# A change to a kernel

A Trainium2 kernel in raw Bass. Each change is traced through the code before it is run; then its result is given, and at the end why.

## The inputs

From the reference program:

~~~python
kernel_name = 'mk_vit_tower_d1_tok_img768_r4_6ebbcb'
~~~

The reference program's inputs, by name, type and shape:

~~~text
x: float32 [32, 3, 96, 96]
L0_tok_W: float32 [192, 768]
L0_tok_b: float32 [192]
L0_attn_w_norm1: float32 [192]
L0_attn_W_in: float32 [384, 192]
L0_attn_W_gate: float32 [384, 192]
L0_attn_W_xproj: float32 [128, 384]
L0_attn_W_dt: float32 [384, 96]
L0_attn_b_dt: float32 [384]
L0_attn_A_log: float32 [384, 16]
L0_attn_D_skip: float32 [384]
L0_attn_W_out: float32 [192, 384]
L0_attn_w_ffn_norm: float32 [192]
L0_attn_W_up: float32 [512, 192]
L0_attn_W_gate_ffn: float32 [512, 192]
L0_attn_W_down: float32 [192, 512]
L0_ffn_scale: float32 [192]
L0_ffn_gate_w: float32 [16, 192]
L0_ffn_gate_b: float32 [16]
L0_ffn_w1: float32 [16, 192, 384]
L0_ffn_b1: float32 [16, 384]
L0_ffn_w2: float32 [16, 192, 192]
L0_ffn_b2: float32 [16, 192]
~~~

## The kernel

This version passes the check below. Parts that the changes do not touch are left out, as marked.

~~~python
from contextlib import ExitStack
import numpy as np
import concourse.bass as bass
import concourse.mybir as mybir
F32 = mybir.dt.float32
F32R = mybir.dt.float32r
ALU = mybir.AluOpType
ACT = mybir.ActivationFunctionType
AX = mybir.AxisListType
P = 128
IMAGES, TOKENS_PER_IMAGE = 32, 36
CHUNK_IMAGES = 8
CHUNKS = IMAGES // CHUNK_IMAGES
T = CHUNK_IMAGES * TOKENS_PER_IMAGE
PATCH_DIM, HIDDEN, INNER, STATES, DT_RANK, FFN_DIM = 768, 192, 384, 16, 96, 512
REST = HIDDEN - P
EXPERTS, TOP_K, EXPERT_DIM = 16, 4, 192
KP = PATCH_DIM // P
NJ = INNER // P
# ... lines 20 to 22 left out
PAIRS = EXPERTS // 2
UNITS = 3 * PAIRS
PAIR_COLS = 6 * P
LIMIT, ALPHA = 7.0, 1.702
PAD_LOGIT = -3.0e38
MIX_ROWS = 32 + EXPERTS
DOWNS = 3 * (UNITS // 2)
CUTS = (4, 7, 7, 7, 7)
NC = len(CUTS)
TOKENS = tuple(n * TOKENS_PER_IMAGE for n in CUTS)
BEGIN = tuple(sum(TOKENS[:c]) for c in range(NC))
TM = max(TOKENS)
HM = TM // 2
# ... lines 36 to 39 left out
FILL_SLOTS, A_SLOTS, STATE_SLOTS, READ_SLOTS = 2, 3, 3, 3
# ... lines 41 to 51 left out
        self.sem, self.per_cut, self.unit = semaphore, per_cut, unit
    def at(self, cut, k):
        return (cut * self.per_cut + k) * self.unit
def stored_pieces(c):
    out, at, end = [], BEGIN[c], BEGIN[c] + TOKENS[c]
    while at < end:
        chunk, first = divmod(at, T)
        n = min(T - first, end - at)
        out.append((at - BEGIN[c], chunk, first, n))
# ... lines 61 to 66 left out
def before_scan():
# ... lines 68 to 73 left out
    turns += [[("xproj", 0), ("dt_in", 0)], [("bc_copy", 0), ("bc_high", 0)],
              [("bc_low", 0), ("delta", 0), ("delta_abs", 0)], [("delta_max", 0)], [("delta", 1), ("delta_abs", 1)],
              [("delta_max", 1), ("delta_exp", 0), ("factor", 0)]]
    for k in range(FACTORS):
        turns.append([("poly", k)] + ([("factor", k + 1)] if k + 1 < FACTORS else []))
    return turns + [[("log1p", 0), ("drive", 0)]]
def c_turns():
    return [[("c_spread", p), ("c_copy", p)] for p in range(C_PAIRS)]
def after_scan():
    turns = [[("outproj", 0)], [("outproj", 1)], [("y1_add", 0), ("square2", 0)], [("variance2", 0)],
             [("roots2", 0), ("power2", 0)], [("diagonal2", 0)], [("spread2", 0)], [("scale2", 0)]]
    for k in range(NF):
        turns += [[("ffn_up", k), ("ffn_tanh", k)], [("ffn_product", k)]]
    return turns + [[("down", 0)], [("down", 1)], [("h1", 0)], [("mean3", 0)], [("center3", 0), ("square3", 0)],
                    [("variance3", 0)], [("roots3", 0), ("power3", 0)], [("diagonal3", 0)], [("spread3", 0)],
                    [("scale3", 0), ("t_high", 0)], [("t_low", 0)]]
def expert_turns():
    unit_turns = []
# ... lines 92 to 102 stand in the diff
    out, downs, ready = [], 0, []
    for n, turn in enumerate(turns):
        out.append(list(turn))
        for step, un in turn:
            if step == "x_scale" and un % 2:
                ready += [(n + 2, 3 * (un // 2) + k) for k in range(3)]
        room = 2 if len(ready) > 3 else 1
        while ready and room and ready[0][0] <= n:
            out[-1].append(("x_down", ready.pop(0)[1]))
            downs += 1
            room -= 1
    while ready:
        out.append([("x_down", ready.pop(0)[1])])
        downs += 1
    assert downs == DOWNS
    return out + [[("x_finish", 0)]]
def of_cut(c, turns):
    return [[(c, *step) for step in turn] for turn in turns]
def schedule():
    out = []
    splits = [(0, "split_w1", n) for n in range(2 * PAIRS)]
    before, after, experts = [], [], []
# ... lines 125 to 128 left out
    def follow():
# ... lines 130 to 132 left out
        if step == "scale3":
            expert(len(experts))
        out.extend(after.pop(0))
        if step == "t_low":
# ... lines 137 to 150 left out
    for c in range(NC):
        if c + 1 < NC:
            before += of_cut(c + 1, before_scan() + c_turns())
        for i in range(SCAN_STEPS):
# ... lines 155 to 165 left out
            for half in range(2):
                if half:
                    out += [(c, "advance", i), (c, "read", i)]
# ... lines 169 to 179 left out
    last = NC - 1
    out += [(last, "collect", SCAN_STEPS - 2), (last, "collect", SCAN_STEPS - 1), (last, "y", NJ - 1)]
    after += of_cut(last, after_scan())
# ... lines 183 to 190 left out
def vit_tower(nc, patches, embed_w, in_w, in_w_rest, xproj_w, dt_w, out_w, ffn_w, ffn_w_rest,
# ... lines 192 to 195 left out
    with ExitStack() as ctx:
        def sb(name, shape, dt=F32):
            return ctx.enter_context(nc.sbuf_tensor(name, shape, dt))
        def bank(name, n=1):
            return ctx.enter_context(nc.psum_tensor(name, [P, n, 512], F32))
        def signal(name, per_cut, unit=1):
            return Signal(ctx.enter_context(nc.semaphore(name)), per_cut, unit)
# ... lines 203 to 214 left out
        w2 = sb("w2", [P, UNITS, HIDDEN])
# ... lines 216 to 226 left out
        at, first = {}, 0
        for name, n in (("embed_b", 2), ("norm1", 2), ("norm2", 2), ("norm3", 2), ("dt_b", NJ),
                        ("skip", NJ), ("b1_gate", UNITS), ("b1_linear", UNITS)):
            at[name] = first
            first += n
        def col(name, k):
            return vec[:, at[name] + k:at[name] + k + 1]
        h0s = sb("h0s", [P, 3, 2, TM])
        y1s = sb("y1s", [P, 3, 2, TM])
        zs = sb("zs", [P, 2, NJ, TM])
        dts = sb("dts", [P, 2, NJ, TM])
        us = sb("us", [P, 2, NJ, TM])
        bc_parts = sb("bc_parts", [P, 2, TM], F32R)
        c_all = sb("c_all", [P, STATES, TM])
        x_patch = sb("x_patch", [P, KP, TM])
        centered = sb("centered", [P, 2, TM])
        squares = sb("squares", [P, 2, TM])
# ... lines 244 to 246 left out
        dt_in = sb("dt_in", [DT_RANK, TM])
        bc = sb("bc", [32, TM])
        sp_exp = sb("sp_exp", [P, NJ, TM])
        factors = sb("factors", [P, FACTOR_SLOTS, NJ, TM])
        gate_tanh = factors[:, 0, 0, :]
        a_bar = sb("a_bar", [P, A_SLOTS, 2 * TM])
        state = sb("state", [P, STATE_SLOTS, 2 * TM])
        read = sb("read", [P, READ_SLOTS, 2 * TM])
        decay_rows = read[0:NJ * GROUPS_PER_BLOCK, 0, 0:P]
        y = sb("y", [P, NJ, TM])
        squares2 = sb("squares2", [P, 2, TM])
# ... lines 258 to 260 left out
        ffn = sb("ffn", [P, NF, TM])
        ffn_tanhs = sb("ffn_tanhs", [P, TM])
        ffn_gate = sb("ffn_gate", [P, TM])
        centered3 = ffn[:, 0:2, :]
        t_in = sb("t_in", [P, 2, TM])
        t_high = sb("t_high", [P, 2, TM], F32R)
        t_low = sb("t_low", [P, 2, TM], F32R)
        base = sb("base", [P, 2, TM])
        logits = sb("logits", [HM, ROW_TILES, EXPERTS + 4])
        replaced = sb("replaced", [HM, ROW_TILES, EXPERTS + 4])
        top8 = sb("top8", [HM, ROW_TILES, 8])
        top4 = sb("top4", [HM, ROW_TILES, 8])
        route = sb("route", [HM, ROW_TILES, EXPERTS])
        chosen = sb("chosen", [HM, ROW_TILES, EXPERTS])
        route_sum = sb("route_sum", [HM, 2, ROW_TILES])
        mix_w = sb("mix_w", [P, TM])
        mix_half = sb("mix_half", [EXPERTS, TM])
        route_rows = sb("route_rows", [P, ROUTE_SLOTS, TM])
        hid = sb("hid", [P, HID_TILES, TM])
# ... lines 280 to 291 stand in the diff
        post = bank("post")[:, 0, :]
        gate_up = bank("gate_up")[:, 0, :]
        linear_up = bank("linear_up")[:, 0, :]
        sums = bank("sums")[:, 0, :]
        mix_rows = [nc.dram_tensor(f"mix_rows{k}", [EXPERTS, TM], F32).ap() for k in range(2)]
        w1_store = nc.dram_tensor("w1_store", [PAIRS, P, 3, PAIR_COLS], F32).ap()
        first_tiles = [signal(f"first_tiles{n}", 0) for n in range(EMBED_PARTS)]
        load_embed = signal("load_embed", 0)
        load_ssm = signal("load_ssm", 0)
        decay_turned = signal("decay_turned", 0)
        load_decay = signal("load_decay", 0)
        load_late = signal("load_late", 0)
        constants = signal("constants", 0)
        rows_zeroed = signal("rows_zeroed", 0)
        in_halved = signal("in_halved", 0)
        bias_raised = signal("bias_raised", 0)
        picks_rounded = signal("picks_rounded", 0)
        decay_exp = signal("decay_exp", 0)
# ... lines 310 to 363 left out
        pe_down = signal("pe_down", 1)
        y2_added = signal("y2_added", 1)
        h1_ready = signal("h1_ready", 1)
        pe_mean3 = signal("pe_mean3", 1)
        is_centered3 = signal("is_centered3", 1)
        base_scaled = signal("base_scaled", 1)
        base_ready = signal("base_ready", 1)
        t_ready = signal("t_ready", 2)
        t_high_ready = signal("t_high_ready", 1)
        t_low_ready = signal("t_low_ready", 1)
        pe_logits = signal("pe_logits", 1)
        route_steps = signal("route_steps", 10)
        route_exp = signal("route_exp", 1)
        pe_mix = signal("pe_mix", 1)
        mix_copied = signal("mix_copied", 1)
        mix_halved = signal("mix_halved", 1)
        mix_kept = signal("mix_kept", 1, 16)
        route_in = [signal(f"route_in{k}", UNITS // ROUTE_SLOTS, 32) for k in range(ROUTE_SLOTS)]
# ... lines 382 to 390 stand in the diff
        glu_ready = signal("glu_ready", UNITS)
        hid_ready = signal("hid_ready", UNITS)
        pe_hid = signal("pe_hid", UNITS // 2)
        result_part = signal("result_part", 3)
        stored = signal("stored", 0)
        block = ctx.enter_context(nc.Block())
        def run(steps):
            for c, step, i in ORDER:
                if step in steps:
                    steps[step](c, i)
        raw_decay = result[:, 2 * P:2 * P + NJ * GROUPS_PER_BLOCK]
        raw_state = result[0:64, 0:2 * P].rearrange("p (k n) -> p k n", k=2)
        def tok(c):
            return TOKENS[c]
        def half(bank_, c, k):
            return bank_[:, k * tok(c):(k + 1) * tok(c)]
        def both(bank_, c):
            return bank_[:, 0:2 * tok(c)].rearrange("p (k t) -> p k t", k=2)
# ... lines 409 to 430 left out
        def _(sp):
# ... lines 432 to 434 left out
            def load_raw(n):
                e, part = divmod(n, 2)
                sp.dma_start(w1_raw[:, n % 3, :, :], expert_w1[e][:, :, part * HALF:(part + 1) * HALF])\
# ... lines 438 to 468 left out
            def x_linear(c, un):
                e = un // 3
                if un % 3 == 2 and (e + 2 < PAIRS or c + 1 < NC):
                    sp.wait_ge(pe_linear.sem, pe_linear.at(c, un + 1))
# ... lines 473 to 480 left out
            def x_scale(c, un):
                if un + ROUTE_SLOTS < UNITS:
                    sp.wait_ge(hid_ready.sem, hid_ready.at(c, un + 1))
                    load_route(c, un + ROUTE_SLOTS)
            def x_finish(c, _):
# ... lines 486 to 489 left out
                for a, chunk, f, n in stored_pieces(c):
                    sp.dma_start(out_rest[chunk][:, f:f + n], result[0:REST, TM + a:TM + a + n])\
# ... lines 492 to 510 left out
            run({"split_w1": split_w1, "embedded": embedded_, "x_start": x_start, "x_scale": x_scale,
# ... lines 512 to 515 left out
        def _(pe):
            def mm(out, lhsT, rhs, start, stop, shared=False):
                return nc.tensor.matmul(out, lhsT, rhs, start=start, stop=stop, skip_group_check=shared)
            def embed(c, part):
# ... lines 520 to 524 left out
                for k in (2 * part, 2 * part + 1):
                    for m in range(2):
                        last = mm(half(pre, c, m), w_embed[:, k, m * P:(m + 1) * P], x_patch[:, k, 0:tok(c)],
                                  k == 0 and m == 0, k == KP - 1, True)
                if part == EMBED_PARTS - 1:
                    last.then_inc(pe_embed.sem, 1)
# ... lines 531 to 542 left out
            def token_means(bank_, x, c, done):
                h = tok(c) // 2
                for i in range(ROW_TILES):
                    o = bank_[0:h, i:i + 1]
                    mm(o, x[:, 0, h * i:h * (i + 1)], mean_ones[:, 0:1], True, False)
                    last = mm(o, x[:, 1, h * i:h * (i + 1)], mean_rest[:, 0:1], False, True)
                last.then_inc(done.sem, 1)
# ... lines 550 to 572 left out
            def xproj(c, _):
                pe.wait_ge(z_ready.sem, z_ready.at(c, NJ))
                for j in range(NJ):
                    last = mm(half(pre, c, 0), w_xproj[:, j, :], zs[:, c % 2, j, 0:tok(c)], j == 0, j == NJ - 1)
                last.then_inc(pe_xproj.sem, 1)
            def delta(c, part):
# ... lines 579 to 583 left out
                for j in ((0, 1) if part == 0 else (2,)):
                    last = mm(half(pre, c, j % 2), w_dt[:, j * P:(j + 1) * P], dt_in[:, 0:tok(c)], True, True)
                last.then_inc(pe_dt.sem, 1)
# ... lines 587 to 589 left out
            def c_spread(c, p):
# ... lines 591 to 597 left out
                for k in range(2):
                    last = pick(half(pre, c, k), 1, 2 * p + k, c)
                last.then_inc(pe_c.sem, 1)
            def fill(c, i):
# ... lines 602 to 607 left out
                for k in range(2):
                    last = pick(half(fills[:, i % FILL_SLOTS, :], c, k), 0, 2 * i % STATES + k, c)
                last.then_inc(pe_b.sem, 1)
            def collect(c, i):
# ... lines 612 to 615 left out
                for k in range(2):
                    last = mm(half(y_sum, c, 0), ident[:, :], half(read[:, i % READ_SLOTS, :], c, k),
                              r == 0 and k == 0, r == STEPS_PER_BLOCK - 1 and k == 1)
                last.then_inc(pe_y.sem, 1)
            def outproj(c, m):
# ... lines 621 to 626 left out
                for j in range(NJ):
                    last = mm(half(post, c, m), w_out[:, j, m * P:(m + 1) * P], y[:, j, 0:tok(c)],
                              j == 0, j == NJ - 1)
                if m:
                    last.then_inc(pe_out.sem, 1)
# ... lines 632 to 644 left out
            def down(c, m):
                if m == 0:
                    pe.wait_ge(ffn_ready.sem, ffn_ready.at(c, NF))
                for k in range(NF):
                    last = mm(half(post, c, m), w_down[:, k, m * P:(m + 1) * P], ffn[:, k, 0:tok(c)],
                              k == 0, k == NF - 1)
                if m:
                    last.then_inc(pe_down.sem, 1)
            def mean3(c, _):
                pe.wait_ge(h1_ready.sem, h1_ready.at(c, 1))
                feature_mean(half(post, c, 0), h0s[:, c % 3], c, pe_mean3)
            def variance3(c, _):
                pe.wait_ge(squared2.sem, squared2.at(c, 2))
                token_means(post, squares2, c, pe_var2)
            def spread3(c, _):
                pe.wait_ge(root_spread2.sem, root_spread2.at(c, 2))
                spread_roots(post, diag_2, 2, c, pe_root2)
            def x_logits(c, _):
                if not c:
                    pe.wait_ge(bias_raised.sem, 1)
                else:
                    pe.wait_ge(gate_min.sem, gate_min.at(c - 1, UNITS))
                pe.wait_ge(t_ready.sem, t_ready.at(c, 2))
                h = tok(c) // 2
                for i in range(ROW_TILES):
                    o = gate_up[0:h, EXPERTS * i:EXPERTS * (i + 1)]
                    mm(o, t_in[:, 0, h * i:h * (i + 1)], w_router[:, :], True, False)
                    last = mm(o, t_in[:, 1, h * i:h * (i + 1)], w_router_rest[:, :], False, True)
# ... lines 673 to 679 stand in the diff
                    last = nc.tensor.transpose(linear_up[0:EXPERTS, h * i:h * (i + 1)], route[0:h, i, :],
                                               ident[0:h, 0:h])
                last.then_inc(pe_mix.sem, 1)
            def x_start(c, _):
                pe.wait_ge(mix_copied.sem, mix_copied.at(c, 1))
                if not c:
                    pe.wait_ge(constants.sem, 1)
                else:
                    pe.wait_ge(result_part.sem, result_part.at(c - 1, 3))
                for m in range(2):
                    mm(half(sums, c, m), b2[:, m * P:(m + 1) * P], mix_w[:, 0:tok(c)], m == 0, False, True)
            def experts_up(bank_, e, first, c):
                cols = slice(first, first + P)
                o = half(bank_, c, 0)
                w = w1[:, e % 2, :, cols]
                high, low = t_high[:, :, 0:tok(c)], t_low[:, :, 0:tok(c)]
                mm(o, w[:, 0, :], high[:, 0, :], True, False)
                mm(o, w[:, 1, :], high[:, 0, :], False, False)
                mm(o, w[:, 0, :], low[:, 0, :], False, False)
                mm(o, w[:, 2, :], high[:, 1, :], False, False)
                return mm(o, w[:, 2, :], low[:, 1, :], False, True)
            def x_gate(c, un):
                e, k = divmod(un, 3)
                if k == 0:
                    pe.wait_ge(w1_in[e % 2].sem, w1_in[e % 2].at(c, e // 2 + 1))
                if un:
                    pe.wait_ge(gate_min.sem, gate_min.at(c, un))
                else:
                    pe.wait_ge(route_steps.sem, route_steps.at(c, 1))
                    pe.wait_ge(t_high_ready.sem, t_high_ready.at(c, 1))
                    pe.wait_ge(t_low_ready.sem, t_low_ready.at(c, 1))
                experts_up(gate_up, e, 2 * k * P, c).then_inc(pe_gate.sem, 1)
# ... lines 712 to 718 stand in the diff
            def x_down(c, n):
                two, part = divmod(n, 3)
                first = 2 * two
                last_pair = two == UNITS // 2 - 1
                if part == 0:
                    pe.wait_ge(hid_ready.sem, hid_ready.at(c, first + 2))
                if part < 2:
                    un = first + part
                    mm(half(sums, c, 0), w2[:, un, 0:P], hid[:, un % HID_TILES, 0:tok(c)], False,
                       un == UNITS - 1, True)
                else:
                    for k in range(2):
                        last = mm(half(sums, c, 1)[k * REST:(k + 1) * REST, :], w2[:, first + k, P:HIDDEN],
                                  hid[:, (first + k) % HID_TILES, 0:tok(c)], False, last_pair, True)
                    last.then_inc(pe_hid.sem, 1)
            run({"embed": embed, "mean": mean, "variance": variance, "spread": spread, "inproj": inproj,
                 "xproj": xproj, "delta": delta, "c_spread": c_spread, "fill": fill, "collect": collect,
                 "outproj": outproj, "variance2": variance2, "spread2": spread2, "ffn_up": ffn_up, "down": down,
# ... lines 737 to 739 left out
        def _(act):
            def activate(out, in_, func, **kw):
                return nc.scalar.activation(out, in_, func, **kw)
            def embedded_(c, _):
# ... lines 744 to 746 left out
                for m in range(2):
                    activate(h0s[:, c % 3, m, 0:tok(c)], half(pre, c, m), ACT.Identity, bias=col("embed_b", m))\
                        .then_inc(embedded.sem, 1)
            def square(c, _):
                act.wait_ge(is_centered.sem, is_centered.at(c, 1))
                activate(squares[:, :, 0:tok(c)], centered[:, :, 0:tok(c)], ACT.Square).then_inc(squared.sem, 1)
                if not c:
                    act.wait_ge(decay_turned.sem, 1)
                    activate(decay_rows[:, :], post[0:NJ * GROUPS_PER_BLOCK, 0:P], ACT.Exp).then_inc(decay_exp.sem, 1)
            def gate(c, j):
                act.wait_ge(pe_in.sem, pe_in.at(c, j + 1))
                activate(gate_tanh[:, 0:tok(c)], half(pre, c, 1), ACT.Tanh, scale=0.5).then_inc(tanh_ready.sem, 1)
            def dt_in_copy(c, _):
                act.wait_ge(pe_xproj.sem, pe_xproj.at(c, 1))
                activate(dt_in[:, 0:tok(c)], half(pre, c, 0)[0:DT_RANK], ACT.Copy).then_inc(dt_in_ready.sem, 1)
            def bc_high(c, _):
# ... lines 763 to 765 left out
                activate(bc_parts[0:32, c % 2, 0:tok(c)], bc[:, 0:tok(c)], ACT.Copy).then_inc(bc_high_done.sem, 1)
            def delta_abs(c, part):
                act.wait_ge(pe_dt.sem, pe_dt.at(c, part + 1))
                for j in ((0, 1) if part == 0 else (2,)):
                    activate(sp_exp[:, j, 0:tok(c)], half(pre, c, j % 2), ACT.Abs, bias=col("dt_b", j))\
                        .then_inc(v_abs.sem, 1)
            def delta_exp(c, _):
                act.wait_ge(v_abs.sem, v_abs.at(c, NJ))
                e = sp_exp[:, :, 0:tok(c)]
                activate(e, e, ACT.Exp, scale=-1.0).then_inc(exp_ready.sem, 1)
            def factor(c, k):
# ... lines 777 to 780 left out
                activate(factors[:, k % FACTOR_SLOTS, :, 0:tok(c)], sp_exp[:, :, 0:tok(c)], ACT.Square,
                         bias=shifts[:, k:k + 1]).then_inc(factor_ready.sem, 1)
            def c_copy(c, p):
# ... lines 784 to 786 left out
                activate(c_all[:, 2 * p:2 * p + 2, 0:tok(c)], both(pre, c), ACT.Copy).then_inc(c_ready.sem, 1)
            def decay_step(c, i):
# ... lines 789 to 797 left out
                for k in range(2):
                    last = activate(over_images(half(a_bar[:, i % A_SLOTS, :], c, k)),
                                    over_images(dts[:, c % 2, j, 0:tok(c)]), ACT.Exp,
                                    scale=decay[:, j, n + k:n + k + 1])
                last.then_inc(decayed.sem, 1)
            def split_w1(_, n):
                e, part = divmod(n, 2)
                cols = slice(part * HALF, (part + 1) * HALF)
# ... lines 806 to 808 left out
                activate(w1[:, e % 2, 0, cols], w1_raw[:, n % 3, 0, :], ACT.Copy)
                activate(w1[:, e % 2, 2, cols], w1_raw[:, n % 3, 1, :], ACT.Copy).then_inc(w1_high_done.sem, 1)
            def square2(c, _):
                act.wait_ge(y1_added.sem, y1_added.at(c, 1))
                activate(squares2[:, :, 0:tok(c)], y1s[:, c % 3, :, 0:tok(c)], ACT.Square).then_inc(squared2.sem, 1)
            def ffn_tanh(c, k):
                act.wait_ge(pe_ffn.sem, pe_ffn.at(c, k + 1))
                activate(ffn_tanhs[:, 0:tok(c)], half(post, c, 0), ACT.Tanh, scale=0.5).then_inc(tanh_ready2.sem, 1)
            def square3(c, _):
                act.wait_ge(is_centered3.sem, is_centered3.at(c, 1))
                activate(squares2[:, :, 0:tok(c)], centered3[:, :, 0:tok(c)], ACT.Square).then_inc(squared2.sem, 1)
            def t_high_copy(c, _):
                if c:
                    act.wait_ge(pe_linear.sem, pe_linear.at(c - 1, UNITS))
                act.wait_ge(t_ready.sem, t_ready.at(c, 2))
                activate(t_high[:, :, 0:tok(c)], t_in[:, :, 0:tok(c)], ACT.Copy).then_inc(t_high_ready.sem, 1)
            def x_exp(c, _):
                act.wait_ge(route_steps.sem, route_steps.at(c, 6))
                r = route[0:tok(c) // 2, :, :]
                activate(r, r, ACT.Exp).then_inc(route_exp.sem, 1)
            def x_mix(c, _):
                act.wait_ge(pe_mix.sem, pe_mix.at(c, 1))
                activate(mix_w[0:EXPERTS, 0:tok(c)], half(linear_up, c, 0)[0:EXPERTS], ACT.Copy)\
                    .then_inc(mix_copied.sem, 1)
                if c:
                    act.wait_ge(mix_kept.sem, mix_kept.at(c - 1, 1))
# ... lines 835 to 846 stand in the diff
                    act.wait_ge(g_one_ready.sem, g_one_ready.at(c, un))
                activate(g_tanh[:, 0:tok(c)], g_min[un % 2][:, 0:tok(c)], ACT.Tanh, scale=ALPHA / 2)\
                    .then_inc(g_tanh_ready.sem, 1)
            def x_one(c, un):
                act.wait_ge(g_tanh_ready.sem, g_tanh_ready.at(c, un + 1))
                if un >= 2:
                    act.wait_ge(glu_ready.sem, glu_ready.at(c, un - 1))
                activate(g_one[un % 2][:, 0:tok(c)], g_tanh[:, 0:tok(c)], ACT.Identity, bias=ones[:, 0:1])\
                    .then_inc(g_one_ready.sem, 1)
            act.wait_ge(load_embed.sem, 16 * len(EMBED_LOADS))
            act.wait_ge(constants.sem, 1)
# ... lines 858 to 864 stand in the diff
            def center(c, _):
                dve.wait_ge(pe_mean.sem, pe_mean.at(c, 1))
                dve.tensor_tensor(centered[:, :, 0:tok(c)], h0s[:, c % 3, :, 0:tok(c)], twice(half(pre, c, 0)),
                                  ALU.subtract).then_inc(is_centered.sem, 1)
            def raise_roots(root, bank_, ln_eps, rms_eps, c, done):
                h = tok(c) // 2
                v = bank_[0:h, 0:ROW_TILES]
                dve.tensor_scalar(root[0:h, 0, 0:ROW_TILES], v, ln_eps, None, ALU.add)
                dve.tensor_scalar(root[0:h, 0, ROW_TILES:], v, 1.0 + rms_eps, ln_eps * rms_eps, ALU.mult, ALU.add)\
                    .then_inc(done.sem, 1)
            def make_diagonal(root, diag, n, c, done):
                h, n = tok(c) // 2, n * ROW_TILES
                dve.tensor_tensor(diag[0:h, 0:n, 0:h], ident[0:h, 0:h].unsqueeze(1).to_broadcast([h, n, h]),
                                  root[0:h, 1, 0:n].unsqueeze(2).to_broadcast([h, n, h]), ALU.mult)\
                    .then_inc(done.sem, 1)
            def roots(c, _):
                dve.wait_ge(pe_var.sem, pe_var.at(c, 1))
                raise_roots(roots_1, pre, 1e-5, 1e-6, c, root_raised)
# ... lines 883 to 885 left out
            def scale(c, _):
                dve.wait_ge(pe_root.sem, pe_root.at(c, 1))
                for m in range(2):
                    dve.scalar_tensor_tensor(normed[:, m, 0:tok(c)], centered[:, m, 0:tok(c)], col("norm1", m),
                                             half(pre, c, 1), ALU.mult, ALU.mult).then_inc(norm_ready.sem, 1)
                    if m == 0:
                        dve.tensor_tensor(y1s[:, c % 3, :, 0:tok(c)], centered[:, :, 0:tok(c)],
                                          twice(half(pre, c, 0)), ALU.mult)
            def z_product(c, j):
                dve.wait_ge(tanh_ready.sem, tanh_ready.at(c, j + 1))
                dve.scalar_tensor_tensor(zs[:, c % 2, j, 0:tok(c)], gate_tanh[:, 0:tok(c)], 1.0, half(pre, c, 0),
                                         ALU.add, ALU.mult).then_inc(z_ready.sem, 1)
# ... lines 898 to 905 left out
            def delta_max(c, part):
                js = (0, 1) if part == 0 else (2,)
                dve.wait_ge(v_abs.sem, v_abs.at(c, js[-1] + 1))
                for j in js:
                    dve.tensor_scalar(us[:, c % 2, j, 0:tok(c)], half(pre, c, j % 2), col("dt_b", j), 0.0,
                                      ALU.add, ALU.max).then_inc(v_max.sem, 1)
            def poly(c, k):
# ... lines 913 to 916 left out
                dve.scalar_tensor_tensor(dt, factors[:, k % FACTOR_SLOTS, :, 0:tok(c)], LOG1P[k][1],
                                         dt if k else sp_exp[:, :, 0:tok(c)], ALU.add, ALU.mult)\
                    .then_inc(poly_done.sem, 1)
            def log1p(c, _):
# ... lines 921 to 923 left out
                dve.scalar_tensor_tensor(dt, dt, LOG1P_SCALE, us[:, c % 2, :, 0:tok(c)], ALU.mult, ALU.add)\
                    .then_inc(poly_done.sem, 1)
            def drive(c, _):
                if not c:
                    dve.wait_ge(poly_done.sem, poly_done.at(c, POLY_STEPS))
                    dve.tensor_tensor(us[:, c % 2, :, 0:tok(c)], dts[:, c % 2, :, 0:tok(c)], zs[:, c % 2, :, 0:tok(c)],
                                      ALU.mult).then_inc(u_ready.sem, 1)
            def drive_b(c, i):
# ... lines 932 to 936 left out
                dve.tensor_tensor(b_x, twice(us[:, c % 2, j, 0:tok(c)]), b_x, ALU.mult).then_inc(bx_ready.sem, 1)
            def advance(c, i):
# ... lines 939 to 944 left out
                dve.tensor_tensor_scan(pair(state, i, c), pair(a_bar, i, c), pair(fills, i, c), 0.0,
                                       ALU.mult, ALU.add).then_inc(scanned.sem, 1)
            def y_block(c, j):
                dve.wait_ge(pe_y.sem, pe_y.at(c, STEPS_PER_BLOCK * (j + 1)))
                dve.scalar_tensor_tensor(y[:, j, 0:tok(c)], zs[:, c % 2, j, 0:tok(c)], col("skip", j),
                                         half(y_sum, c, 0), ALU.mult, ALU.add).then_inc(y_ready.sem, 1)
            def y1_add(c, _):
                dve.wait_ge(pe_out.sem, pe_out.at(c, 1))
                y1 = y1s[:, c % 3, :, 0:tok(c)]
                dve.tensor_tensor(y1, y1, both(post, c), ALU.add).then_inc(y1_added.sem, 1)
# ... lines 955 to 960 left out
            def scale2(c, _):
                dve.wait_ge(pe_root2.sem, pe_root2.at(c, 1))
                for m in range(2):
                    dve.scalar_tensor_tensor(normed2[:, m, 0:tok(c)], y1s[:, c % 3, m, 0:tok(c)], col("norm2", m),
                                             half(post, c, 0), ALU.mult, ALU.mult).then_inc(norm_ready2.sem, 1)
            def ffn_product(c, k):
                dve.wait_ge(tanh_ready2.sem, tanh_ready2.at(c, k + 1))
                dve.scalar_tensor_tensor(ffn_gate[:, 0:tok(c)], ffn_tanhs[:, 0:tok(c)], 1.0, half(post, c, 0),
                                         ALU.add, ALU.mult).then_inc(ffn_gated.sem, 1)
                dve.wait_ge(ffn_gated.sem, ffn_gated.at(c, k + 1))
                dve.scalar_tensor_tensor(ffn[:, k, 0:tok(c)], ffn_gate[:, 0:tok(c)], 0.5, half(post, c, 1),
                                         ALU.mult, ALU.mult).then_inc(ffn_ready.sem, 1)
            def h1(c, _):
                dve.wait_ge(pe_down.sem, pe_down.at(c, 1))
                y1, h0 = y1s[:, c % 3, :, 0:tok(c)], h0s[:, c % 3, :, 0:tok(c)]
                dve.tensor_tensor(y1, y1, both(post, c), ALU.add).then_inc(y2_added.sem, 1)
                dve.wait_ge(y2_added.sem, y2_added.at(c, 1))
                dve.tensor_tensor(h0, h0, y1, ALU.add).then_inc(h1_ready.sem, 1)
# ... lines 979 to 988 left out
            def scale3(c, _):
                dve.wait_ge(pe_root2.sem, pe_root2.at(c, 2))
                for m in range(2):
                    dve.scalar_tensor_tensor(t_in[:, m, 0:tok(c)], centered3[:, m, 0:tok(c)], col("norm3", m),
                                             half(post, c, 1), ALU.mult, ALU.mult).then_inc(t_ready.sem, 1)
                dve.tensor_tensor(base[:, :, 0:tok(c)], centered3[:, :, 0:tok(c)], twice(half(post, c, 0)), ALU.mult)\
                    .then_inc(base_scaled.sem, 1)
            def t_low_rest(c, _):
                dve.wait_ge(t_high_ready.sem, t_high_ready.at(c, 1))
                dve.tensor_tensor(t_low[:, :, 0:tok(c)], t_in[:, :, 0:tok(c)], t_high[:, :, 0:tok(c)].bitcast(F32),
                                  ALU.subtract).then_inc(t_low_ready.sem, 1)
            def x_topk(c, _):
# ... lines 1001 to 1005 left out
                dve.tensor_tensor(scores, gate_up[0:h, 0:ROW_TILES * E].rearrange("p (i e) -> p i e", e=E),
                                  b_router[0:h, :].unsqueeze(1).to_broadcast([h, ROW_TILES, E]), ALU.add)\
# ... lines 1008 to 1010 left out
                for i in range(ROW_TILES):
                    last = dve.max(top8[0:h, i, :], logits[0:h, i, 0:E])
                last.then_inc(route_steps.sem, 1)
# ... lines 1014 to 1017 left out
                for i in range(ROW_TILES):
                    last = dve.match_replace(replaced[0:h, i, :], top4[0:h, i, :], logits[0:h, i, :], -PAD_LOGIT)
                last.then_inc(route_steps.sem, 1)
                dve.wait_ge(route_steps.sem, route_steps.at(c, 4))
                dve.tensor_tensor(chosen[0:h, :, :], replaced[0:h, :, 0:E], scores, ALU.not_equal)\
                    .then_inc(route_steps.sem, 1)
                dve.tensor_tensor(route[0:h, :, :], scores, top8[0:h, :, 0:1].to_broadcast([h, ROW_TILES, E]),
                                  ALU.subtract).then_inc(route_steps.sem, 1)
            def x_route(c, _):
                E, h = EXPERTS, tok(c) // 2
                r = route[0:h, :, :]
                dve.wait_ge(route_steps.sem, route_steps.at(c, 5))
                dve.wait_ge(route_exp.sem, route_exp.at(c, 1))
                dve.tensor_tensor(r, r, chosen[0:h, :, :], ALU.mult).then_inc(route_steps.sem, 1)
                dve.wait_ge(route_steps.sem, route_steps.at(c, 7))
                dve.reduce_sum(route_sum[0:h, 0, :], r, AX.X).then_inc(route_steps.sem, 1)
                dve.wait_ge(route_steps.sem, route_steps.at(c, 8))
                dve.reciprocal(route_sum[0:h, 1, :], route_sum[0:h, 0, :]).then_inc(route_steps.sem, 1)
                dve.wait_ge(route_steps.sem, route_steps.at(c, 9))
                dve.tensor_tensor(r, r, route_sum[0:h, 1, :].unsqueeze(2).to_broadcast([h, ROW_TILES, E]), ALU.mult)\
                    .then_inc(route_steps.sem, 1)
            def x_min(c, un):
                dve.wait_ge(pe_gate.sem, pe_gate.at(c, un + 1))
                if un >= 2:
# ... lines 1042 to 1053 stand in the diff
                    dve.wait_ge(stored.sem, 16 * stores_until(c - 1))
                dve.wait_ge(base_ready.sem, base_ready.at(c, 1))
                dve.wait_ge(pe_hid.sem, pe_hid.at(c, UNITS // 2))
                dve.tensor_tensor(result[:, 0:n], base[:, 0, 0:n], half(sums, c, 0), ALU.add)\
                    .then_inc(result_part.sem, 1)
                rest = result[0:REST, TM:TM + n]
                dve.tensor_tensor(rest, base[0:REST, 1, 0:n], half(sums, c, 1)[0:REST], ALU.add)\
                    .then_inc(result_part.sem, 1)
                dve.wait_ge(result_part.sem, result_part.at(c, 2))
                dve.tensor_tensor(rest, rest, half(sums, c, 1)[REST:P], ALU.add).then_inc(result_part.sem, 1)
            dve.memset(mean_rest[0:REST, :], 1 / HIDDEN)
            dve.memset(mean_rest[REST:P, :], 0.0)
            dve.memset(w_in_rest[REST:P, :, :], 0.0)
            dve.memset(pick_state[64:P, :, :].bitcast(F32), 0.0)
            dve.memset(w_ffn_rest[REST:P, :, :], 0.0)
            dve.memset(w_router_rest[REST:P, :], 0.0).then_inc(rows_zeroed.sem, 1)
            dve.wait_ge(load_embed.sem, 16 * len(EMBED_LOADS))
            dve.wait_ge(constants.sem, 1)
            run({"center": center, "roots": roots, "diagonal": diagonal, "scale": scale, "z": z_product,
                 "bc_copy": bc_copy, "bc_low": bc_low, "delta_max": delta_max, "poly": poly, "log1p": log1p,
# ... lines 1074 to 1080 stand in the diff
            def take_roots(root, n, c, done):
                h, n = tok(c) // 2, n * ROW_TILES
                pool.tensor_tensor(root[0:h, 1, 0:n], root[0:h, 0, 0:n], minus_half[0:h, 0:n], ALU.pow)\
                    .then_inc(done.sem, 1)
            def power(c, _):
                pool.wait_ge(root_raised.sem, root_raised.at(c, 1))
                take_roots(roots_1, 2, c, root_taken)
            def power2(c, _):
                pool.wait_ge(root_raised2.sem, root_raised2.at(c, 1))
                take_roots(roots_2, 1, c, root_taken2)
            def power3(c, _):
                pool.wait_ge(root_raised2.sem, root_raised2.at(c, 2))
                take_roots(roots_2, 2, c, root_taken2)
            def scale(c, _):
                if not c:
                    pool.wait_ge(load_decay.sem, 16 * NJ)
                    pool.tensor_scalar(decay[:, :, :], decay[:, :, :], -1.0, None, ALU.mult)\
                        .then_inc(decay_ready.sem, 1)
                    pool.tensor_scalar(pick_state[0:64, :, :], raw_state, 1.0, None, ALU.mult)\
                        .then_inc(picks_rounded.sem, 1)
            def split_w1(_, n):
                e, part = divmod(n, 2)
                cols = slice(part * HALF, (part + 1) * HALF)
# ... lines 1104 to 1111 left out
            def drive(c, _):
                if c:
                    pool.wait_ge(poly_done.sem, poly_done.at(c, POLY_STEPS))
                    pool.tensor_tensor(us[:, c % 2, :, 0:tok(c)], dts[:, c % 2, :, 0:tok(c)],
                                       zs[:, c % 2, :, 0:tok(c)], ALU.mult).then_inc(u_ready.sem, 1)
            def read_states(c, i):
                _, n = states_of(i)
                if i < STEPS_PER_BLOCK:
                    pool.wait_ge(c_ready.sem, c_ready.at(c, i + 1))
                pool.wait_ge(scanned.sem, scanned.at(c, i + 1))
                if i >= READ_SLOTS:
                    pool.wait_ge(pe_y.sem, pe_y.at(c, i - READ_SLOTS + 1))
                elif c:
                    pool.wait_ge(pe_y.sem, pe_y.at(c - 1, SCAN_STEPS - READ_SLOTS + i + 1))
                pool.tensor_tensor(by_state(pair(read, i, c)), by_state(pair(state, i, c)),
                                   c_all[:, n:n + 2, 0:tok(c)], ALU.mult).then_inc(read_out.sem, 1)
            def outproj(c, m):
                if not c and not m:
                    pool.wait_ge(load_late.sem, 16 * len(LATE_LOADS))
                    linear = vec[:, at["b1_linear"]:at["b1_linear"] + UNITS]
                    pool.tensor_scalar(linear, linear, 1.0, None, ALU.add).then_inc(bias_raised.sem, 1)
            def scale3(c, _):
# ... lines 1134 to 1150 stand in the diff
                pool.wait_ge(glu_ready.sem, glu_ready.at(c, un + 1))
                pool.wait_ge(route_in[slot].sem, route_in[slot].at(c, un // ROUTE_SLOTS + 1))
                if un >= HID_TILES:
                    pool.wait_ge(pe_hid.sem, pe_hid.at(c, (un - HID_TILES) // 2 + 1))
                pool.tensor_tensor(hid[:, un % HID_TILES, 0:tok(c)], glu[:, 0:tok(c)], route_rows[:, slot, 0:tok(c)],
                                   ALU.mult).then_inc(hid_ready.sem, 1)
            pool.memset(ones[:, :], 1.0)
            pool.memset(minus_half[:, :], -0.5)
            for k, (shift, _) in enumerate(LOG1P):
                pool.memset(shifts[:, k:k + 1], shift)
            pool.memset(a_bar[:, :, :], 0.0)
            pool.memset(bc_parts[:, :, :].bitcast(F32), 0.0)
            pool.memset(mix_w[:, :], 0.0)
            pool.memset(b2[:, :], 0.0)
            pool.memset(logits[:, :, EXPERTS:EXPERTS + 4], PAD_LOGIT)
            pool.memset(top4[:, :, TOP_K:8], PAD_LOGIT).then_inc(constants.sem, 1)
            pool.wait_ge(constants.sem, 1)
            pool.wait_ge(load_ssm.sem, 16 * len(SSM_LOADS))
            pool.tensor_scalar(w_in[:, 0, :], w_in[:, 0, :], 0.5, None, ALU.mult)
# ... lines 1170 to 1176 stand in the diff
def _tiles(w, n):
    return w.reshape(n, P, -1).transpose(1, 0, 2)
def _picks():
    unit = np.zeros((MIX_ROWS, UNITS, P), np.float32)
    group = np.zeros((P, 2 * 4, P), np.float32)
    state = np.zeros((2 * 32, 2, P), np.float32)
    total = np.zeros((P, 4, 32), np.float32)
    col = np.arange(P)
    for part in range(2):
        for un in range(UNITS):
            pair, k = divmod(un, 3)
            expert = 2 * pair + (k if k < 2 else col // REST)
            unit[32 * part + expert, un, col] = 0.5
        for q in range(8):
            group[64 * part + D8 * q + col // STATES, q, col] = 1
        for k in range(2):
            state[32 * part + STATES * k + col % STATES, k, col] = 1
    for q in range(4):
        total[col, q, D8 * q + col // STATES] = 1
    return unit, group, state, total
def _layout(i):
# ... lines 1198 to 1213 left out
    I = EXPERT_DIM
# ... lines 1215 to 1220 left out
    b1 = units(b1).reshape(UNITS, 2, P)
    w2 = w2.reshape(PAIRS, 2, I, HIDDEN)
    w2 = np.concatenate([w2[:, :, :P], w2[:, :, P:].reshape(PAIRS, 1, P, HIDDEN)], axis=1)
    a["expert_w2"] = w2.transpose(2, 0, 1, 3).reshape(P, UNITS, HIDDEN)
# ... lines 1225 to 1248 left out
~~~

## The check

Each version is built for the chip and then run in the instruction-level simulator with its race detector on. The run must end, and the outputs must be finite and agree with the reference within bounds. A version can fail by a data race, a semaphore race, a deadlock, NaN or inf, wrong values, a read of memory that it has not written, or a refusal by the build. The simulator fills memory that was never written with NaN and refuses most reads of bytes that still belong to an earlier tile. The race detector takes semaphore waits and drains, with what follows from them, as order. Queue order serves between TensorE's matmuls and transposes, except in the row-tile case below; on another engine it does not order a compute instruction's write after an earlier compute instruction's read, whatever the distance. It also counts as data races, when nothing orders them, two engines on one PSUM bank and 32-partition quadrant, reads included; two matmuls from different row tiles of one tiling mode into one bank and quadrant; and two Pool instructions in which different Q7 cores both read or both write the same 16 partitions, the cores being counted from each operand's start partition. A wait on an engine's compute instruction covers its earlier compute instructions. Most reads of SBUF or PSUM bytes last written under another tensor's name are refused, padding included.

## Change 1, to the kernel above

~~~diff
--- before.py
+++ after.py
@@ -92,11 +92,11 @@
     for un in range(UNITS):
         first, second = [("x_gate", un)], [("x_linear", un), ("x_min", un), ("x_tanh", un), ("x_one", un)]
         if un:
-            first += [("x_copy", un - 1), ("x_clip", un - 1), ("x_gated", un - 1), ("x_glu", un - 1)]
+            first += [("x_low", un - 1), ("x_gated", un - 1), ("x_glu", un - 1)]
             second += [("x_scale", un - 1)]
         unit_turns += [first, second]
     last = UNITS - 1
-    unit_turns += [[("x_copy", last), ("x_clip", last), ("x_gated", last), ("x_glu", last)], [("x_scale", last)]]
+    unit_turns += [[("x_low", last), ("x_gated", last), ("x_glu", last)], [("x_scale", last)]]
     turns = [[("x_logits", 0)], [("x_topk", 0)], [("x_exp", 0)] + unit_turns[0],
              [("x_route", 0), ("x_min", 0), ("x_tanh", 0), ("x_one", 0)], [("x_turn", 0)], [("x_mix", 0)],
              [("x_linear", 0)], [("x_start", 0)]] + unit_turns[2:]
@@ -280,12 +280,12 @@
         result = sb("result", [P, 2 * TM])
         HALF = PAIR_COLS // 2
         w1 = sb("w1", [P, 2, 3, PAIR_COLS], F32R)
-        scratch = sb("scratch", [P, max(10 * TM, 3 * 2 * HALF)])
+        scratch = sb("scratch", [P, max(9 * TM, 3 * 2 * HALF)])
         w1_raw = scratch[:, 0:3 * 2 * HALF].rearrange("p (b a n) -> p b a n", b=3, a=2)
         def piece(n):
             return scratch[:, n * TM:(n + 1) * TM]
-        l_raw, g_tanh, glu = (piece(0), piece(1)), piece(2), piece(3)
-        g_min, l_clip, g_one = (piece(4), piece(5)), (piece(6), piece(7)), (piece(8), piece(9))
+        g_tanh, glu, l_min = piece(0), piece(1), piece(2)
+        g_min, g_one, product = (piece(3), piece(4)), (piece(5), piece(6)), (piece(7), piece(8))
         fills = bank("fills", FILL_SLOTS)
         y_sum = bank("y_sum")[:, 0, :]
         pre = bank("pre")[:, 0, :]
@@ -382,9 +382,8 @@
         w1_in = [signal(f"w1_in{k}", PAIRS // 2, 16) for k in range(2)]
         pe_gate = signal("pe_gate", UNITS)
         pe_linear = signal("pe_linear", UNITS)
-        linear_copied = signal("linear_copied", UNITS)
         gate_min = signal("gate_min", UNITS)
-        linear_clip = signal("linear_clip", UNITS)
+        linear_min = signal("linear_min", UNITS)
         g_tanh_ready = signal("g_tanh_ready", UNITS)
         g_one_ready = signal("g_one_ready", UNITS)
         gated = signal("gated", UNITS)
@@ -673,7 +672,7 @@
                 last.then_inc(pe_logits.sem, 1)
             def x_turn(c, _):
                 if c:
-                    pe.wait_ge(linear_copied.sem, linear_copied.at(c - 1, UNITS))
+                    pe.wait_ge(linear_min.sem, linear_min.at(c - 1, UNITS))
                 pe.wait_ge(route_steps.sem, route_steps.at(c, 10))
                 h = tok(c) // 2
                 for i in range(ROW_TILES):
@@ -712,7 +711,7 @@
             def x_linear(c, un):
                 e, k = divmod(un, 3)
                 if un:
-                    pe.wait_ge(linear_copied.sem, linear_copied.at(c, un))
+                    pe.wait_ge(linear_min.sem, linear_min.at(c, un))
                 else:
                     pe.wait_ge(mix_copied.sem, mix_copied.at(c, 1))
                 experts_up(linear_up, e, (2 * k + 1) * P, c).then_inc(pe_linear.sem, 1)
@@ -835,12 +834,6 @@
                 act.wait_ge(mix_copied.sem, mix_copied.at(c, 1))
                 activate(mix_half[:, 0:tok(c)], mix_w[0:EXPERTS, 0:tok(c)], ACT.Copy, scale=0.5)\
                     .then_inc(mix_halved.sem, 1)
-            def x_copy(c, un):
-                act.wait_ge(pe_linear.sem, pe_linear.at(c, un + 1))
-                if un >= 2:
-                    act.wait_ge(linear_clip.sem, linear_clip.at(c, un - 1))
-                activate(l_raw[un % 2][:, 0:tok(c)], half(linear_up, c, 0), ACT.Identity, bias=col("b1_linear", un))\
-                    .then_inc(linear_copied.sem, 1)
             def x_tanh(c, un):
                 act.wait_ge(gate_min.sem, gate_min.at(c, un + 1))
                 if un:
@@ -858,7 +851,7 @@
             run({"embedded": embedded_, "square": square, "gate": gate, "dt_in": dt_in_copy, "bc_high": bc_high,
                  "delta_abs": delta_abs, "delta_exp": delta_exp, "factor": factor, "c_copy": c_copy,
                  "decay": decay_step, "split_w1": split_w1, "square2": square2, "ffn_tanh": ffn_tanh,
-                 "square3": square3, "t_high": t_high_copy, "x_exp": x_exp, "x_mix": x_mix, "x_copy": x_copy,
+                 "square3": square3, "t_high": t_high_copy, "x_exp": x_exp, "x_mix": x_mix,
                  "x_tanh": x_tanh, "x_one": x_one})
         @block.vector
         def _(dve):
@@ -1042,12 +1035,18 @@
                     dve.wait_ge(gated.sem, gated.at(c, un - 1))
                 dve.tensor_scalar(g_min[un % 2][:, 0:tok(c)], half(gate_up, c, 0), col("b1_gate", un), LIMIT,
                                   ALU.add, ALU.min).then_inc(gate_min.sem, 1)
-            def x_clip(c, un):
-                dve.wait_ge(linear_copied.sem, linear_copied.at(c, un + 1))
+            def x_low(c, un):
+                dve.wait_ge(pe_linear.sem, pe_linear.at(c, un + 1))
+                if un:
+                    dve.wait_ge(gated.sem, gated.at(c, un))
+                dve.tensor_scalar(l_min[:, 0:tok(c)], half(linear_up, c, 0), col("b1_linear", un),
+                                  1.0 + LIMIT, ALU.add, ALU.min).then_inc(linear_min.sem, 1)
+            def x_gated(c, un):
+                dve.wait_ge(linear_min.sem, linear_min.at(c, un + 1))
                 if un >= 2:
-                    dve.wait_ge(gated.sem, gated.at(c, un - 1))
-                dve.tensor_scalar(l_clip[un % 2][:, 0:tok(c)], l_raw[un % 2][:, 0:tok(c)], 1.0 + LIMIT, 1.0 - LIMIT,
-                                  ALU.min, ALU.max).then_inc(linear_clip.sem, 1)
+                    dve.wait_ge(glu_ready.sem, glu_ready.at(c, un - 1))
+                dve.scalar_tensor_tensor(product[un % 2][:, 0:tok(c)], l_min[:, 0:tok(c)], 1.0 - LIMIT,
+                                         g_min[un % 2][:, 0:tok(c)], ALU.max, ALU.mult).then_inc(gated.sem, 1)
             def x_finish(c, _):
                 n = tok(c)
                 if c:
@@ -1074,7 +1073,7 @@
                  "drive": drive, "drive_b": drive_b, "advance": advance, "y": y_block, "y1_add": y1_add,
                  "roots2": roots2, "diagonal2": diagonal2, "scale2": scale2, "ffn_product": ffn_product, "h1": h1,
                  "center3": center3, "roots3": roots3, "diagonal3": diagonal3, "scale3": scale3,
-                 "t_low": t_low_rest, "x_topk": x_topk, "x_route": x_route, "x_min": x_min, "x_clip": x_clip,
+                 "t_low": t_low_rest, "x_topk": x_topk, "x_route": x_route, "x_min": x_min, "x_low": x_low, "x_gated": x_gated,
                  "x_finish": x_finish})
         @block.gpsimd
         def _(pool):
@@ -1134,17 +1133,12 @@
                 pool.wait_ge(base_scaled.sem, base_scaled.at(c, 1))
                 b = base[:, :, 0:tok(c)]
                 pool.tensor_tensor(b, b, h0s[:, c % 3, :, 0:tok(c)], ALU.add).then_inc(base_ready.sem, 1)
-            def x_gated(c, un):
-                pool.wait_ge(gate_min.sem, gate_min.at(c, un + 1))
-                pool.wait_ge(linear_clip.sem, linear_clip.at(c, un + 1))
-                if un:
-                    pool.wait_ge(hid_ready.sem, hid_ready.at(c, un))
-                pool.tensor_tensor(glu[:, 0:tok(c)], g_min[un % 2][:, 0:tok(c)], l_clip[un % 2][:, 0:tok(c)], ALU.mult)\
-                    .then_inc(gated.sem, 1)
             def x_glu(c, un):
                 pool.wait_ge(gated.sem, gated.at(c, un + 1))
                 pool.wait_ge(g_one_ready.sem, g_one_ready.at(c, un + 1))
-                pool.tensor_tensor(glu[:, 0:tok(c)], glu[:, 0:tok(c)], g_one[un % 2][:, 0:tok(c)], ALU.mult)\
+                if un:
+                    pool.wait_ge(hid_ready.sem, hid_ready.at(c, un))
+                pool.tensor_tensor(glu[:, 0:tok(c)], product[un % 2][:, 0:tok(c)], g_one[un % 2][:, 0:tok(c)], ALU.mult)\
                     .then_inc(glu_ready.sem, 1)
             def x_scale(c, un):
                 slot = un % ROUTE_SLOTS
@@ -1170,7 +1164,7 @@
             pool.tensor_scalar(w_in_rest[0:REST, 0, :], w_in_rest[0:REST, 0, :], 0.5, None, ALU.mult)\
                 .then_inc(in_halved.sem, 1)
             run({"scale": scale, "power": power, "power2": power2, "power3": power3, "split_w1": split_w1,
-                 "drive": drive, "read": read_states, "outproj": outproj, "scale3": scale3, "x_gated": x_gated, "x_glu": x_glu,
+                 "drive": drive, "read": read_states, "outproj": outproj, "scale3": scale3, "x_glu": x_glu,
                  "x_scale": x_scale})
 def _twice(w):
     return np.concatenate([w, w[..., P:HIDDEN]], axis=-1)
~~~

### Trace

1. The hunks, in order.
- `expert_turns`: `x_copy`, `x_clip` become one `x_low`; `x_gated` and `x_glu` stay in place.
- `scratch`: 10·TM becomes 9·TM. Pieces are now `g_tanh` 0, `glu` 1, `l_min` 2 (single), `g_min` 3/4, `g_one` 5/6, `product` 7/8.
- Semaphores: `linear_copied` and `linear_clip` go, `linear_min` comes.
- PE `x_turn` and `x_linear` wait on `linear_min`.
- ACT loses `x_copy`, a reader of `linear_up` there.
- DVE gains `x_low` (reads `linear_up`, writes `l_min`) and `x_gated` (writes `product`).
- Pool loses `x_gated`; `x_glu` now reads `product` and writes `glu`, with the `hid_ready` wait.
- The `run` tables follow.

2. Space. TM = 7·36 = 252. HALF = 384, so `w1_raw` needs 2304 columns; 9·252 = 2268. `scratch` shrinks from 2520 to 2304 columns, and the last piece ends at 2268. It fits.

3. Arithmetic. The old chain was (l + b1) clipped by min 8 and max −6, then times `g_min`, then times `g_one`. The new chain is `ALU.add, ALU.min` with `col("b1_linear", un)` and 8, then max −6 and mult by `g_min`, then `g_one`. The values are the same. `b1_linear` is raised by Pool under `bias_raised`, which PE waits for in `x_logits` of cut 0, ahead of every `x_low`.

4. Operands. `x_low` takes one PSUM tensor and a [P,1] SBUF scalar and writes fp32 to SBUF. `x_gated` takes two SBUF tensors, both starting at partition 0, so the quadrant hazard of the vector engine does not arise. Pool reads only SBUF in `x_glu`. All are legal.

5. Can PE overwrite `linear_up` while `x_low` reads it? `x_linear(c, un)` waits `linear_min.at(c, un)`, that is, `x_low(un-1)` done. At a new cut `x_turn` waits `linear_min.at(c - 1, UNITS)`. No bank conflict here.

6. Is the single `l_min` safe? `x_low(un)` waits `gated.at(c, un)`, so `x_gated(un-1)`, its reader, is done. For un = 0 of a later cut, DVE has passed `x_finish(c-1)`, whose `pe_hid` wait follows from `hid_ready`, `glu_ready` and `gated`. Its read by `x_gated(un)` follows `linear_min.at(c, un + 1)`. Ordered.

7. `product[un % 2]`: `x_gated(un)` waits `glu_ready.at(c, un - 1)`, so `x_glu(un-2)` is done. The first two units of a later cut are covered by `x_finish(c-1)` as above. `glu`: `x_glu(un)` waits `hid_ready.at(c, un)`, so `x_scale(un-1)` has read it. Also ordered.

8. `g_min[un % 2]` has two readers: `x_gated(un)`, now on DVE, and `x_tanh(un)` on ACT. The writer `x_min(un)` waits only `pe_gate.at(c, un + 1)` and, for un >= 2, `gated.at(c, un - 1)`. Does that order it after ACT's `x_tanh(un-2)`?

In the old code `gated(un-2)` came from Pool after `linear_clip`, which came after `linear_copied(un-2)`, an ACT increment by `x_copy(un-2)`. In the turns `x_copy(un-2)` stood in the first turn of un-1, after `x_tanh(un-2)` on the ACT queue. A wait on a compute instruction covers its engine's earlier compute instructions, so the removed block carried that order.

9. The new chain, with un = 5 of the last cut, c = 4, slot `g_min[1]`, last read by ACT in `x_tanh(3)`.
- `gated.at(4, 4)`: `x_gated(3)` done. It waits `linear_min` for unit 3 and `glu_ready.at(4, 2)`, i.e. `x_glu(1)`.
- `x_low(3)` waits `pe_linear` for unit 3; `x_linear(3)` waits `linear_min` for unit 2. These are PE and DVE only.
- `x_gated(4)` stands earlier on DVE and waits `glu_ready.at(4, 3)`: `x_glu(2)`, which waits `g_one_ready` for unit 2. That covers `x_one(2)` and `x_tanh(2)` on ACT, and stops there, since `x_tanh(3)` follows `x_one(2)`.
- `pe_gate.at(4, 6)`: `x_gate(5)` waits `gate_min.at(4, 5)`, i.e. `x_min(4)`, a DVE increment.

None reaches `x_tanh(3)`.

10. Could another path carry it? `g_tanh_ready` for unit 3 is waited for only by `x_one(3)`. `g_one_ready` for unit 3 is waited for by `x_tanh(4)` and `x_glu(3)`. `glu_ready` for unit 3 reaches DVE through `x_gated(5)`, which stands after `x_min(5)` in the DVE queue.

`x_down` on PE: `x_scale(first+1)` sits in the second turn of first+2, and the down is eligible two turns later, in the second turn of first+3. Before `x_gate(5)` the latest such turn is the second of 4, so first + 3 <= 4 and first = 0 (even): `hid_ready` for units 0 and 1 only. No help.

SP loads of `w1`: `x_gate` waits `w1_in` only at k == 0; for un = 5, k = 2. `x_gate(3)` needs pair 1's load, issued before `x_tanh(3)`. No help either.

11. Does other ACT work intervene? For un = 2 it does: `x_mix` follows `x_tanh(0)` on ACT and `x_linear(0)` waits `mix_copied`, so that unit is covered. During a scan of the next cut, decay steps may cover others by chance; those lines are left out. But cut 4 has no next cut, and its expert turns come after `scale3` and the `t_low` turn, so the ACT stream there holds only `x_tanh` and `x_one` for later units. The open pair at un = 5 (and the following ones) stands.

12. Physically ACT may well read in time, but the detector asks for order from semaphores, and the write on DVE follows a read on ACT with no chain between. The old `gated` wait looks sufficient only because it still covers the multiply that reads `g_min`.

13. Remaining: deadlock. `x_low(un)` needs `x_linear(un)` and `gated(un-1)`; `x_gated(un)` needs `x_glu(un-2)`; `x_glu(un)` needs `x_scale(un-1)`, earlier on Pool. There is no cycle. `g_one[un % 2]` is guarded by `glu_ready.at(c, un - 1)`, and `x_one(un)` still waits it. `g_tanh` is guarded by the `g_one_ready.at(c, un)` wait in `x_tanh`.

14. Weighing: values, space, operands and the new buffers hold. The loss of `x_copy` from ACT leaves `x_min(un)` writing `g_min[un % 2]` with no order after `x_tanh(un-2)`, on every schedule in the last cut. The forecast is a data race in SBUF between VectorE and ScalarE.

Verdict before the run: it fails with a data race (chance of passing: 6 in 100).

### Result

The version failed with a data race.

~~~text
RaceCondition: Single-core race (core 0)
WRITE(scratch) without proper synchronization with prior op READ(scratch) which is Activation instruction #202, but this WRITE is only synchronized with Activation instructions through #201.
Prior Instruction I-4200 : ACT Activation wait:S[g_one_ready]>=1 out=[dt.float32@scratch_set:[[2304, 128], [1, 144]]] in=[dt.float32@scratch_set+1008:[[2304, 128], [1, 144]], 0, 0.851, 0] func=ActivationFunctionType.Tanh  update:S[g_tanh_ready]++1
Current Instruction I-5844 : DVE TensorScalarPtr wait:S[gated]>=2 out=[dt.float32@scratch_set+1008:[[2304, 128], [1, 144]]] in=[dt.float32@gate_up_set:[[512, 128], [1, 144]], dt.float32@vec_set+17:[[62, 128], [1, 1]], 7] op0=AluOpType.add reverse0=False op1=AluOpType.min reverse1=False apply_transpose=False is_tensor_scalar_addr=False is_scalar_tensor_tensor=False is_tensor_tensor_scan=False negate_second_output=False  update:S[gate_min]++1
~~~

## Trying a fix

Step 8 found this. Width 144 means cut 0, and offset 1008 = 4·252 is `g_min[1]`. The prior op, waiting `g_one_ready` >= 1, is `x_tanh(1)`. The write, with `gated` >= 2 and `vec` column 17 = 14 + 3, is `x_min(3)`, a pair earlier than step 9's.

~~~diff
--- before.py
+++ after.py
@@ -1034,4 +1034,5 @@
                 if un >= 2:
                     dve.wait_ge(gated.sem, gated.at(c, un - 1))
+                    dve.wait_ge(g_tanh_ready.sem, g_tanh_ready.at(c, un - 1))
                 dve.tensor_scalar(g_min[un % 2][:, 0:tok(c)], half(gate_up, c, 0), col("b1_gate", un), LIMIT,
                                   ALU.add, ALU.min).then_inc(gate_min.sem, 1)
~~~

`g_tanh_ready.at(c, un - 1)` counts `x_tanh(un-2)`, so both readers of the slot now precede `x_min(un)`. Units 0 and 1 of later cuts follow `x_finish`. The next tanh waits for `x_one`, which waits for the counted one, so the count is no semaphore race. The awaited tanh needs only earlier units, so no cycle arises. The main risk is another order that `x_copy` carried into left-out lines; the printed chains show none. Chance of passing: 90 in 100.

The patched version passed the check.

The run confirms that one added wait in `x_min` is enough for the simulator's check; the patched version was not run on a chip. It cures the fault. It gives up only DVE's freedom to start `x_min(un)` before `x_tanh(un-2)` ends, and nothing of the change. The same wait in `x_gated(un-1)`, which stands ahead of `x_min(un)` on DVE, should also serve; that was not run. That units 0 and 1 of a later cut stand after `x_finish` of the cut before rests partly on schedule lines left out; the passing run agrees with it.

## Why change 1 failed

By the check's statement, a wait on an engine's compute instruction covers its earlier compute instructions, so `gated` orders ACT's reads only as far as its own chain reaches ACT. In the passing kernel `x_copy(un-2)` stood after `x_tanh(un-2)` on ACT, and `linear_copied` and `linear_clip` carried that order into Pool's `gated`. The Trainium skill's architecture page calls unsynced concurrent access a real hazard: on a chip a late ACT could read a later unit's gate. Harm there is possible, not run.

The trace in hindsight. Steps 8 to 10 decided it, and they hold: the order that the deleted `x_copy` carried was lost, and for un >= 3 no other printed chain replaces it. Step 9 worked cut 4, un = 5, and step 14 named the last cut, too widely, since by step 11 `mix_copied` still orders un = 2; the report comes sooner, at cut 0, un = 3, where the printed chains reach ACT only up to `x_one(0)` and `x_mix(0)`, both before `x_tanh(1)`. Step 11's account of other ACT work rests partly on left-out schedule lines, and step 12's "Physically ACT may well read in time" is a guess. The failing run settles the pair in cut 0 and does not show the one in cut 4. The patched version passed with the one wait, so the check found no second fault, which agrees with steps 3 to 7 and 13.

To carry over. When a stage is moved off an engine, list the waits downstream of its removed increment and check whether that increment also ordered earlier reads or writes on the same queue, here `x_tanh` before the reuse of `g_min`. A kept wait may still name the right semaphore yet cover only one of the buffer's two readers.
